# A change to a kernel

A Trainium2 kernel in Tile for eight cores. Each change is traced through the code before it is run; then its result is given, and at the end why.

## The inputs

From the reference program:

~~~python
kernel_name = 'mk_seq_preln_d1_jaxref_r8_4b14d4'
_drawn_inputs = setup_float32
def setup_float32(seed: int=0):
    np.random.seed(seed)
    _w = jnp.asarray
    def _L0_attn_setup():
        import jax, jax.numpy as jnp
        import numpy as np
        HEADS = 16
        def _fm(t):
            return jax.nn.elu(t) + 1.0
        key = jax.random.key(0)
        ks = jax.random.split(key, 9)
        B, N, D = (4, 1024, 128)
        s = 1.0 / np.sqrt(D)
        return {'x': jax.random.normal(ks[0], (B, N, D), dtype=jnp.float32), 'wq': jax.random.normal(ks[1], (D, D), dtype=jnp.float32) * s, 'bq': jnp.zeros((D,), dtype=jnp.float32), 'wk': jax.random.normal(ks[2], (D, D), dtype=jnp.float32) * s, 'bk': jnp.zeros((D,), dtype=jnp.float32), 'wv': jax.random.normal(ks[3], (D, D), dtype=jnp.float32) * s, 'bv': jnp.zeros((D,), dtype=jnp.float32), 'wo': jax.random.normal(ks[4], (D, D), dtype=jnp.float32) * s, 'bo': jnp.zeros((D,), dtype=jnp.float32)}
    _L0_attn_in = _L0_attn_setup()
    def _L0_ffn_setup():
        import jax, jax.numpy as jnp
        import numpy as np
        B, S, D, E, F = (2, 256, 128, 8, 512)
        key = jax.random.key(0)
        ks = jax.random.split(key, 4)
        return {'hidden_states': jax.random.normal(ks[0], (B, S, D), dtype=jnp.float32), 'Wr': jax.random.normal(ks[1], (D, E), dtype=jnp.float32) * (1.0 / np.sqrt(D)), 'W1': jax.random.normal(ks[2], (E, D, F), dtype=jnp.float32) * (1.0 / np.sqrt(D)), 'b1': jnp.zeros((E, F), dtype=jnp.float32), 'W2': jax.random.normal(ks[3], (E, F, D), dtype=jnp.float32) * (1.0 / np.sqrt(F)), 'b2': jnp.zeros((E, D), dtype=jnp.float32)}
    _L0_ffn_in = _L0_ffn_setup()
    _d = {'L0_attn_x': _L0_attn_in['x'], 'L0_attn_wq': _L0_attn_in['wq'], 'L0_attn_bq': _L0_attn_in['bq'], 'L0_attn_wk': _L0_attn_in['wk'], 'L0_attn_bk': _L0_attn_in['bk'], 'L0_attn_wv': _L0_attn_in['wv'], 'L0_attn_bv': _L0_attn_in['bv'], 'L0_attn_wo': _L0_attn_in['wo'], 'L0_attn_bo': _L0_attn_in['bo'], 'L0_ffn_Wr': _L0_ffn_in['Wr'], 'L0_ffn_W1': _L0_ffn_in['W1'], 'L0_ffn_b1': _L0_ffn_in['b1'], 'L0_ffn_W2': _L0_ffn_in['W2'], 'L0_ffn_b2': _L0_ffn_in['b2']}
    _x0 = _d['L0_attn_x']
    _d['L0_attn_x'] = jax.random.normal(jax.random.fold_in(jax.random.key(0), 1), (4, 512, 128), dtype=_x0.dtype)
    del _x0
    return _d
def setup_float32(seed=0):
    import zlib
    import numpy as np
    out = dict(_drawn_inputs(seed))
    spreads = {'L0_attn_bq': (0.0, 2.0),
     'L0_attn_bk': (0.0, 2.0),
     'L0_attn_bv': (0.0, 0.1),
     'L0_attn_bo': (0.0, 0.1),
     'L0_ffn_b1': (0.0, 0.314),
     'L0_ffn_b2': (0.0, 0.1)}
    factors = {}
    for name, (base, spread) in spreads.items():
        noise = np.random.default_rng([zlib.crc32(name.encode()), seed]).standard_normal(out[name].shape)
        drawn = base * np.exp(spread * noise) if base else spread * noise
        out[name] = jnp.asarray(drawn.astype(out[name].dtype))
    for name, factor in factors.items():
        out[name] = (out[name] * factor).astype(out[name].dtype)
    return out
def setup_inputs():
    return {k: jnp.asarray(v).astype(jnp.bfloat16) for k, v in setup_float32(0).items()}
~~~

## The kernel

This version passes the check below.

~~~python
from concourse import bass, libnrt, mybir
F32 = mybir.dt.float32
BF = mybir.dt.bfloat16
U32 = mybir.dt.uint32
I32 = mybir.dt.int32
ACT = mybir.ActivationFunctionType
ALU = mybir.AluOpType
AX = mybir.AxisListType
ENG = mybir.EngineType
CAP = 64
def input_shard_spec():
    return {"L0_attn_x": (("core_a", "core_b"), None, None)}
def kernel(tc, ins, outs):
    nc = tc.nc
    out = outs[0]
    W = {k.replace("L0_attn_", "").replace("L0_ffn_", ""): v[tuple(slice(None) for _ in v.shape)] for k, v in ins.items()}
    V, S, T, G, Y = nc.vector, nc.scalar, nc.tensor, nc.gpsimd, nc.sync
    with tc.sbuf_pool(name="sb", bufs=1) as sb, tc.psum_pool(name="ps", bufs=1) as ps:
        def st(shape, dt=BF, name=None):
            return sb.tile(shape, dt, name=name, tag=name)
        def bank(b, shape, name, dt=F32):
            return ps.tile(shape, dt, name=name, tag=f"b{b}")
        with tc.manual_schedule(engines={ENG.PE, ENG.Activation, ENG.DVE, ENG.Pool, ENG.SP}):
            body(tc, nc, W, V, S, T, G, Y, st, bank, out)
def body(tc, nc, W, V, S, T, G, Y, st, bank, out):
    xa = st([128, 4, 128], name="xa")
    wkvq = st([128, 384], name="wkvq")
    wr = st([128, 8], name="wr")
    wo = st([128, 128], name="wo")
    bo = st([128, 1], name="bo")
    w1 = st([128, 8, 512], name="w1")
    w2 = st([128, 8, 512], name="w2")
    bkq = st([128, 256], name="bkq")
    b1 = st([128, 512], name="b1")
    b2 = st([128, 128], name="b2")
    row = st([128, 2, 8], name="row")
    vb1 = st([128, 256], name="vb1")
    Y.dma_start(out=xa[:], in_=W["x"][0].rearrange("(p j) d -> p j d", j=4))
    S.dma_start(out=wkvq[:, 0:128], in_=W["wk"])
    ones = st([128, 128], name="ones")
    eights = st([128, 128], name="eights")
    V.memset(ones[:], 1.0)
    V.memset(bkq[:], 0.0)
    V.memset(bkq[0:2, :], 1.0)
    V.memset(b1[:], 0.0)
    V.memset(b2[:], 0.0)
    ones4 = ones[:].unsqueeze(1).broadcast_to([128, 4, 128])
    Y.dma_start(out=bkq[0:1, 0:128], in_=W["bk"].unsqueeze(0))
    S.dma_start(out=wkvq[:, 256:384], in_=W["wq"])
    S.preload_act_table_set("natural_log_exp_and_others")
    Y.dma_start(out=bkq[0:1, 128:256], in_=W["bq"].unsqueeze(0))
    Y.dma_start(out=wo[:], in_=W["wo"])
    Y.dma_start(out=wr[:], in_=W["Wr"])
    Y.dma_start(out=wkvq[:, 128:256], in_=W["wv"])
    Y.dma_start(out=b1[0:8, :], in_=W["b1"])
    Y.dma_start(out=b2[0:8, :], in_=W["b2"])
    Y.dma_start(out=w1[:], in_=W["W1"].rearrange("e d f -> d e f"))
    Y.dma_start(out=w2[:], in_=W["W2"].rearrange("e (p c) d -> p e (c d)", c=4))
    epsc = st([128, 1], F32, name="epsc")
    epsz = st([128, 1], F32, name="epsz")
    neg1 = st([128, 1], F32, name="neg1")
    V.memset(epsc[:], 1e-5)
    V.memset(neg1[:], -1.0)
    V.memset(epsz[:], 1e-6)
    CW = st([128, 272], name="CW")
    C, ident = CW[:, 0:128], CW[:, 128:256]
    G.affine_select(ident, ones[:], [[-1, 128]], ALU.is_equal, 0.0, base=0, channel_multiplier=1)
    G.dma_start(out=vb1[:, 0:128], in_=W["bv"].unsqueeze(0).broadcast_to([128, 128]))
    G.dma_start(out=bo[:], in_=W["bo"].unsqueeze(1))
    hpl = G.partition_id() % 2
    G.memset(vb1[:, 128:256], 1.0)
    bm = st([128, 128], name="bm")
    bmt = st([128, 128], name="bmt")
    G.affine_select(bmt[:].rearrange("p (a b) -> p a b", b=8), ones[:].rearrange("p (a b) -> p a b", b=8),
                    [[-8, 16], [0, 8]], ALU.is_ge, 0.0, base=0, channel_multiplier=1)
    G.affine_select(bm[:].rearrange("p (a b) -> p a b", b=8), bmt[:].rearrange("p (a b) -> p a b", b=8),
                    [[8, 16], [0, 8]], ALU.is_ge, 0.0, base=7, channel_multiplier=-1)
    every = [st([128, 8, 128], name=f"every{t}") for t in range(2)]
    V.tensor_scalar(C, ident, 1.0 / 128, None, ALU.subtract)
    V.memset(eights[:], 8.0)
    def spin(b, n, k=4):
        warm = bank(b, [128, 512], f"warm{nc.next_id()}")
        for _ in range(n):
            T.matmul(warm[:, 0:128 * k], ones[:], ones4[:, 0:k, :], start=True, stop=True)
    pT = [bank((1, 5)[g], [128, 2, 128], f"pT{g}", BF) for g in range(2)]
    pcwk = bank(0, [128, 128], "pcwk")
    pbk = bank(2, [128, 128], "pbk")
    pcwv = bank(6, [128, 256], "pcwv")
    wc = st([128, 384], name="wc")
    bk1 = st([128, 128], F32, name="bk1")
    stt = st([128, 4, 6], F32, name="stt")
    mv = st([128, 4, 2], F32, name="mv")
    lnv = st([128, 4], F32, name="lnv")
    rs = st([128, 4], F32, name="rs")
    rso = st([128, 2], name="rso")
    xT = st([128, 4, 128], name="xT")
    xs = st([128, 4, 128], name="xs")
    xoT = st([128, 2, 128], name="xoT")
    u1 = st([128, 4, 128], F32, name="u1")
    ek = st([128, 4, 128], name="ek")
    kf = st([128, 4, 128], name="kf")
    spin(7, 5, 4)
    for j in range(2):
        T.transpose(pT[0][:, j, :], xa[:, j, :], ident)
    T.matmul(pcwk[:], C, wkvq[:, 0:128], start=True, stop=True)
    for j in range(2):
        T.transpose(pT[1][:, j, :], xa[:, 2 + j, :], ident)
    T.matmul(pbk[:], ones[:], bkq[:, 0:128], start=True, stop=True)
    spin(7, 1, 2)
    for j in range(4):
        V.bn_stats(stt[:, j, :], xa[:, j, :])
    for j in range(4):
        V.bn_aggr(mv[:, j, :], stt[:, j, :])
    V.tensor_copy(xT[:, 2:4, :], pT[1][:])
    S.copy(xT[:, 0:2, :], pT[0][:])
    S.copy(wc[:, 0:128], pcwk[:])
    S.activation(lnv[:], mv[:, :, 1], ACT.Ln, bias=epsc[:], scale=1.0)
    S.copy(bk1[:], pbk[:])
    S.activation(rs[:], lnv[:], ACT.Exp, scale=-0.5)
    pkk = [bank((3, 4)[g], [128, 2, 128], f"pkk{g}") for g in range(2)]
    for i in range(2):
        T.matmul(pkk[0][:, i, :], xT[:, i, :], wc[:, 0:128], start=True, stop=True)
    for i in range(2):
        T.matmul(pkk[1][:, i, :], xT[:, 2 + i, :], wc[:, 0:128], start=True, stop=True)
    T.matmul(pcwv[:, 128:256], C, wkvq[:, 256:384], start=True, stop=True)
    spin(7, 1, 4)
    G.tensor_copy(xoT[:], xT[:, bass.ds(hpl, 2, step=2), :])
    G.tensor_copy(rso[:], rs[:, bass.ds(hpl, 2, step=2)])
    def k_in(j):
        V.scalar_tensor_tensor(u1[:, j, :], pkk[j // 2][:, j % 2, :], rs[:, j:j + 1], bk1[:], ALU.mult, ALU.add)
    def k_exp(g):
        S.activation(ek[:, 2 * g:2 * g + 2, :], u1[:, 2 * g:2 * g + 2, :], ACT.Exp, bias=neg1[:], scale=1.0)
    def k_out(E, g):
        sl = slice(2 * g, 2 * g + 2)
        E.scalar_tensor_tensor(kf[:, sl, :], ek[:, sl, :], 1.0, u1[:, sl, :], ALU.min, ALU.max)
    def x_norm(j):
        G.tensor_scalar(xs[:, j, :], xa[:, j, :], rs[:, j:j + 1], None, ALU.mult)
    for j in range(4):
        k_in(j)
    for j in range(2, 4):
        x_norm(j)
    for j in range(2):
        S.activation(xs[:, j, :], xa[:, j, :], ACT.Copy, scale=rs[:, j:j + 1])
    k_exp(0)
    S.copy(wc[:, 256:384], pcwv[:, 128:256])
    k_exp(1)
    prs = bank(1, [128, 2, 128], "prs")
    pwT = bank(0, [128, 128], "pwT", BF)
    woT = st([128, 128], name="woT")
    pset = bank(2, [128, 8], "pset")
    xnT = st([128, 2, 128], name="xnT")
    pq = bank(5, [128, 2, 128], "pq")
    eq_ = st([128, 2, 128], name="eq_")
    qT = st([128, 2, 128], name="qT")
    WO = st([128, 264], name="WO")
    for t in range(2):
        T.matmul(prs[:, t, :], rso[:, t:t + 1].broadcast_to([128, 128]), ident, start=True, stop=True)
    T.matmul(pq[:], bkq[:, 128:256], ones4[:, 0:2, :], start=True, stop=False)
    T.matmul(pset[:], C, wr[:], start=True, stop=True)
    T.transpose(pwT[:], wo[:], ident)
    V.tensor_tensor(xnT[:], xoT[:], prs[:], ALU.mult)
    V.tensor_copy(CW[:, 256:264], pset[:])
    spin(7, 1, 4)
    T.matmul(pq[:], wc[:, 256:384], xnT[:], start=False, stop=True)
    T.matmul(pcwv[:, 0:128], C, wkvq[:, 128:256], start=True, stop=True)
    spin(7, 1, 1)
    k_out(V, 0)
    S.activation(eq_[:], pq[:], ACT.Exp, bias=neg1[:], scale=1.0)
    k_out(V, 1)
    V.tensor_tensor(CW[:, 264:272], pset[:], CW[:, 256:264], ALU.subtract)
    S.copy(woT[:], pwT[:])
    S.copy(wc[:, 128:256], pcwv[:, 0:128])
    V.scalar_tensor_tensor(qT[:], eq_[:], 1.0, pq[:], ALU.min, ALU.max)
    G.tensor_copy(WO[:, 128:256], wo[:])
    G.memset(row[:], 0.0)
    G.iota(row[0:1], [[0, 2], [1, 8]], base=-256, channel_multiplier=0, allow_small_or_imprecise_dtypes=True)
    io8 = st([128, 2, 8], U32, name="io8")
    G.iota(io8[:], [[0, 2], [1, 8]], base=0, channel_multiplier=0)
    up = st([128, 128], name="up")
    G.affine_select(up[:], eights[:], [[1, 128]], ALU.is_gt, 0.0, base=0, channel_multiplier=-1)
    ohs = st([128, 8, CAP], name="ohs")
    G.affine_select(ohs[:], ones[:, 0:CAP].unsqueeze(1).broadcast_to([128, 8, CAP]), [[1, 8], [0, CAP]], ALU.is_equal, 0.0,
                    base=0, channel_multiplier=-1)
    iosl = st([128, 8, CAP], name="iosl")
    G.iota(iosl[:], [[1, 8], [8, CAP]], base=-256, channel_multiplier=0, allow_small_or_imprecise_dtypes=True)
    iocol = st([128, 4], F32, name="iocol")
    G.iota(iocol[0:CAP, :], [[2, 4]], base=-256, channel_multiplier=8, allow_small_or_imprecise_dtypes=True)
    G.iota(iocol[CAP:128, :], [[2, 4]], base=-255, channel_multiplier=8, allow_small_or_imprecise_dtypes=True)
    pM = bank(7, [128, 128], "pM")
    pk0 = bank(4, [128, 128], "pk0")
    pk1 = bank(3, [128, 128], "pk1")
    MT = st([128, 128], name="MT")
    BD = st([128, 2, 128], name="BD")
    pset2 = bank(2, [128, 136], "pset2")
    for j in range(2):
        T.matmul(pM[:], xs[:, j, :], kf[:, j, :], start=(j == 0), stop=False)
    for i in range(2):
        T.matmul(pk1[:], kf[:, i, :], vb1[:, 128:256], start=(i == 0), stop=False)
    for i in range(2):
        T.matmul(pk0[:], kf[:, i, :], vb1[:, 0:128], start=(i == 0), stop=False)
    for j in range(2, 4):
        T.matmul(pM[:], xs[:, j, :], kf[:, j, :], start=False, stop=(j == 3))
    for i in range(2, 4):
        T.matmul(pk1[:], kf[:, i, :], vb1[:, 128:256], start=False, stop=(i == 3))
    for i in range(2, 4):
        T.matmul(pk0[:], kf[:, i, :], vb1[:, 0:128], start=False, stop=False)
    T.matmul(pset2[:, 0:128], woT[:], CW[:, 0:128], start=True, stop=True)
    T.matmul(pset2[:, 128:136], woT[:], CW[:, 256:264], start=True, stop=False)
    T.matmul(pset2[:, 128:136], woT[:], CW[:, 264:272], start=False, stop=True)
    S.copy(MT[:], pM[:])
    S.copy(WO[:, 0:128], pset2[:, 0:128])
    S.copy(WO[:, 256:264], pset2[:, 128:136])
    V.tensor_tensor(BD[:, 1, :], pk1[:], bm[:], ALU.mult)
    T.matmul(pk0[:], MT[:], wc[:, 128:256], start=False, stop=True)
    V.tensor_tensor(BD[:, 0, :], pk0[:], bm[:], ALU.mult)
    p2 = bank(0, [128, 2, 256], "p2")
    pl = bank(6, [128, 2, 8], "pl")
    lz = st([128, 2, 128], F32, name="lz")
    zz = st([128, 2, 128], F32, name="zz")
    sc = st([128, 2, 128], name="sc")
    bob = bo[:].broadcast_to([128, 128])
    pden = bank(5, [128, 2, 128], "pden")
    pnum = bank(1, [128, 2, 128], "pnum")
    for t in range(2):
        T.matmul(pden[:, t, :], BD[:, 1, :], qT[:, t, :], start=True, stop=True)
    for t in range(2):
        T.matmul(pnum[:, t, :], BD[:, 0, :], qT[:, t, :], start=True, stop=True)
    for t in range(2):
        S.activation(lz[:, t, :], pden[:, t, :], ACT.Ln, bias=epsz[:], scale=1.0)
    for t in range(2):
        S.activation(zz[:, t, :], lz[:, t, :], ACT.Exp, scale=-1.0)
    for t in range(2):
        T.matmul(p2[:, t, :], xoT[:, t, :], CW[:, 0:256], start=(t == 0), stop=False, skip_group_check=True)
    for t in range(2):
        T.matmul(pl[:, t, :], xoT[:, t, :], CW[:, 256:264], start=(t == 0), stop=False, skip_group_check=True)
        T.matmul(pl[:, t, :], xoT[:, t, :], CW[:, 264:272], start=False, stop=False, skip_group_check=True)
    for t in range(2):
        T.matmul(p2[:, t, :], bob, CW[:, 0:256], start=False, stop=False, skip_group_check=True)
        T.matmul(pl[:, t, :], bob, CW[:, 256:264], start=False, stop=False, skip_group_check=True)
        T.matmul(pl[:, t, :], bob, CW[:, 264:272], start=False, stop=False, skip_group_check=True)
    spin(4, 1, 4)
    pcm = bank(7, [128, 24], "pcm")
    T.matmul(pcm[:, 0:16], ones[:], row[:].rearrange("p a b -> p (a b)"), start=True, stop=False, skip_group_check=True)
    for t in range(2):
        V.tensor_tensor(sc[:, t, :], pnum[:, t, :], zz[:, t, :], ALU.mult)
    for t in range(2):
        T.matmul(pl[:, t, :], sc[:, t, :], WO[:, 256:264], start=False, stop=True, skip_group_check=True)
        T.matmul(p2[:, t, :], sc[:, t, :], WO[:, 0:256], start=False, stop=True, skip_group_check=True)
    sq = st([128, 2, 128], name="sq")
    ssq = st([128, 2], F32, name="ssq")
    ln2 = st([128, 2], F32, name="ln2")
    rn2 = st([128, 2], F32, name="rn2")
    hr = st([128, 2], F32, name="hr")
    l8 = st([128, 2, 8], F32, name="l8")
    ix = st([128, 2, 8], U32, name="ix")
    eqn = st([128, 2, 8], name="eqn")
    dl = st([128, 2, 8], F32, name="dl")
    vj = st([128, 2, 8], F32, name="vj")
    v = st([128, 2], F32, name="v")
    vb = st([128, 2], name="vb")
    x2c = st([128, 2, 128], name="x2c")
    x2g = st([128, 2, 128], F32, name="x2g")
    identF = st([128, 128], F32, name="identF")
    G.tensor_copy(identF[:], ident)
    P = [st([128, 2, 4, CAP], name=f"P{q}") for q in range(2)]
    PT = st([128, 4, 2, 128], name="PT")
    spin(4, 2, 4)
    for t in range(2):
        S.activation(sq[:, t, :], p2[:, t, 0:128], ACT.Square, accum_out=ssq[:, t:t + 1])
    for t in range(2):
        V.max(l8[:, t, :], pl[:, t, :])
    for t in range(2):
        V.max_index(ix[:, t, :], l8[:, t, :], pl[:, t, :])
    V.tensor_tensor(eqn[:], io8[:], ix[:, :, 0:1].broadcast_to([128, 2, 8]), ALU.is_equal)
    V.tensor_copy(x2c[:], p2[:, :, 0:128])
    T.matmul(pcm[:, 0:8], up[:], eqn[:, 0, :], start=False, stop=True, skip_group_check=True)
    T.matmul(pcm[:, 8:16], up[:], eqn[:, 1, :], start=False, stop=False, skip_group_check=True)
    T.matmul(pcm[:, 8:16], eights[:], eqn[:, 0, :], start=False, stop=True, skip_group_check=True)
    T.matmul(pcm[:, 16:24], eights[:], eqn[:, 0, :], start=False, stop=False, skip_group_check=True)
    T.matmul(pcm[:, 16:24], eights[:], eqn[:, 1, :], start=False, stop=True, skip_group_check=True)
    S.activation(ln2[:], ssq[:], ACT.Ln, bias=epsc[:], scale=1.0 / 128)
    S.activation(rn2[:], ln2[:], ACT.Exp, scale=-0.5)
    S.preload_act_table_set("gelu_and_others")
    for t in range(2):
        V.scalar_tensor_tensor(vj[:, t, :], pcm[:, 8 * t:8 * t + 8], 1.0, eqn[:, t, :], ALU.mult, ALU.mult, accum_out=v[:, t:t + 1])
    for q in range(2):
        for t in range(2):
            V.tensor_scalar(P[q][:, t], iosl[:, 4 * q:4 * q + 4, :], v[:, t:t + 1], rn2[:, t:t + 1], ALU.is_equal, ALU.mult)
    G.tensor_copy(vb[:], v[:])
    pre = [bank(b, [128, 2, 4, CAP], f"pre{b}") for b in (4, 2, 3)]
    def hidden_bias(i, dst):
        for k in range(2):
            c = 2 * (i % 2) + k
            T.matmul(dst[:, k], b1[:, c::4], ohs[:, 4 * (i // 2):4 * (i // 2) + 4, :], start=(k == 0), stop=False, skip_group_check=True)
    def hidden(i, dst, src):
        for k in range(2):
            c = 2 * (i % 2) + k
            for j in range(4):
                e = 4 * (i // 2) + j
                T.matmul(dst[:, k, j, :], w1[:, e, c::4], src[:, e, :], start=False, stop=True, skip_group_check=True)
    def slot_bias(dst, firsts):
        for g in range(4):
            T.matmul(dst[g], ohs[:, 2 * g:2 * g + 2, :].rearrange("p a b -> p (a b)"), b2[:],
                     start=(g in firsts), stop=False, skip_group_check=True)
    def project(q, dst, src, c):
        for j in range(4):
            e = 4 * q + j
            T.matmul(dst[e // 2][CAP * (e % 2):CAP * (e % 2) + CAP, :], src[:, c, j, :], w2[:, e, 128 * c:128 * c + 128],
                     start=False, stop=(c == 3), skip_group_check=True)
    for i in range(3):
        hidden_bias(i, pre[i])
    pg = [bank((5, 1)[q], [128, 4, CAP], f"pg{q}") for q in range(2)]
    xe = st([128, 8, CAP], name="xe")
    for q in range(2):
        for t in range(2):
            T.matmul(pg[q][:], x2c[:, t, :], P[q][:, t], start=(t == 0), stop=(t == 1))
    pvr = bank(7, [128, 2, 128], "pvr")
    cm = st([128, 1], F32, name="cm")
    flag = st([1, 1], I32, name="flag")
    ALLE = (ENG.PE, ENG.Activation, ENG.DVE, ENG.Pool, ENG.SP)
    regs = nc.alloc_registers("passes", engines=ALLE)
    reg = {r.engine: r for r in regs}
    def load_flag(e):
        nc.reg_load(reg[e], flag[0:1, 0:1])
    V.tensor_copy(xe[:, 0:4, :], pg[0][:])
    S.copy(xe[:, 4:8, :], pg[1][:])
    V.tensor_tensor(dl[:], pl[:], l8[:, :, 0:1].broadcast_to([128, 2, 8]), ALU.subtract)
    V.tensor_scalar(hr[:], rn2[:], 0.5, None, ALU.mult)
    V.tensor_tensor(dl[:], dl[:], hr[:].unsqueeze(2).broadcast_to([128, 2, 8]), ALU.mult)
    V.tensor_reduce(cm[:], pcm[:, 16:24], AX.X, ALU.max)
    V.tensor_copy(flag[:], cm[0:1, :])
    load_flag(ENG.Pool)
    load_flag(ENG.SP)
    pre.append(bank(6, [128, 2, 4, CAP], "pre6"))
    for t in range(2):
        T.matmul(pvr[:, t, :], vb[:, t:t + 1].broadcast_to([128, 128]), ident, start=True, stop=True)
    th = st([128, 2, 8], F32, name="th")
    S.activation(th[:], dl[:], ACT.Tanh)
    for t in range(2):
        G.memset(every[t][:], 0.0)
    h = [st([128, 4, 4, CAP], name=f"h{q}") for q in range(2)]
    osb = st([128, 4, 128], name="osb")
    poA = bank(5, [128, 2, 128], "poA")
    poB = [bank((1, 4)[g], [128, 128], f"poB{g}") for g in range(2)]
    po = [poA[:, 0, :], poA[:, 1, :], poB[0][:], poB[1][:]]
    for i in range(4):
        if i == 3:
            hidden_bias(3, pre[3])
        hidden(i, pre[i], xe)
        if i < 3:
            S.activation(h[i // 2][:, 2 * (i % 2):2 * (i % 2) + 2], pre[i][:], ACT.Gelu)
        if i == 1:
            load_flag(ENG.Activation)
    for k in range(2):
        S.activation(h[1][:, 2 + k], pre[3][:, k], ACT.Gelu)
    slot_bias(po, (0, 2, 3))
    for c in range(4):
        project(0, po, h[0], c)
    es = st([128, 2], F32, name="es")
    ta = st([128, 2, 8], F32, name="ta")
    tb = st([128, 2, 8], F32, name="tb")
    pmx = st([128, 2], F32, name="pmx")
    vr = st([128, 2, 128], name="vr")
    def match(g, dst, codes):
        V.tensor_scalar(dst[:, g], codes[:], iocol[:, g:g + 1], None, ALU.is_equal)
    V.tensor_copy(vr[:], pvr[:])
    V.tensor_scalar(ta[:], th[:], -1.0, 1.0, ALU.mult, ALU.add)
    match(0, PT, vr)
    V.reciprocal(ta[:], ta[:])
    match(1, PT, vr)
    load_flag(ENG.DVE)
    V.scalar_tensor_tensor(tb[:], th[:], 1.0, ta[:], ALU.add, ALU.mult)
    match(2, PT, vr)
    V.tensor_reduce(es[:], tb[:], AX.X, ALU.add)
    match(3, PT, vr)
    V.reciprocal(pmx[:], es[:])
    for t in range(2):
        V.tensor_scalar(x2g[:, t, :], p2[:, t, 128:256], es[:, t:t + 1], None, ALU.mult)
    V.tensor_copy(osb[:, 0:2, :], poA[:])
    y = st([128, 2, 128], name="y")
    yp = [bank((0, 7)[t], [128, 128], f"yp{t}") for t in range(2)]
    def combine(q, dst, tokens, slots):
        for t in range(2):
            for g in (2 * q, 2 * q + 1):
                T.matmul(dst[t][:], tokens[:, g, t, :], slots[:, g, :], start=False, stop=(g == 3), skip_group_check=True)
    for c in range(3):
        project(1, po, h[1], c)
    for t in range(2):
        T.matmul(yp[t][:], identF[:], x2g[:, t, :], start=True, stop=False, skip_group_check=True)
    project(1, po, h[1], 3)
    combine(0, yp, PT, osb)
    S.copy(osb[:, 3, :], po[3])
    V.tensor_copy(osb[:, 2, :], po[2])
    combine(1, yp, PT, osb)
    load_flag(ENG.PE)
    fv = nc.snap(regs, min_val=0, max_val=8 * 256)
    vq = st([128, 2], F32, name="vq")
    vlo = st([128, 2], F32, name="vlo")
    vqb = st([128, 2], name="vqb")
    def more():
        V.tensor_scalar(vq[:], vq[:], -8.0 * CAP, None, ALU.add)
        V.tensor_scalar(vlo[:], vq[:], -256.0, -2048.0, ALU.is_lt, ALU.mult)
        V.tensor_tensor(vqb[:], vq[:], vlo[:], ALU.add)
        for q in range(2):
            for t in range(2):
                V.tensor_scalar(P[q][:, t], iosl[:, 4 * q:4 * q + 4, :], vq[:, t:t + 1], rn2[:, t:t + 1], ALU.is_equal, ALU.mult)
        xe2 = st([128, 8, CAP], name="xe2")
        pg2 = bank(2, [128, 8, CAP], "pg2")
        for q in range(2):
            for t in range(2):
                T.matmul(pg2[:, 4 * q:4 * q + 4, :], x2c[:, t, :], P[q][:, t], start=(t == 0), stop=(t == 1))
        V.tensor_copy(xe2[:], pg2[:])
        h2 = [st([128, 4, 4, CAP], name=f"h2{q}") for q in range(2)]
        for i in range(4):
            pr = bank((3, 6)[i % 2], [128, 2, 4, CAP], f"pr{i}")
            hidden_bias(i, pr)
            hidden(i, pr, xe2)
            S.activation(h2[i // 2][:, 2 * (i % 2):2 * (i % 2) + 2], pr[:], ACT.Gelu)
        PT2 = st([128, 4, 2, 128], name="PT2")
        vr2 = st([128, 2, 128], name="vr2")
        pv2 = bank(2, [128, 2, 128], "pv2")
        for t in range(2):
            T.matmul(pv2[:, t, :], vqb[:, t:t + 1].broadcast_to([128, 128]), ident, start=True, stop=True)
        V.tensor_copy(vr2[:], pv2[:])
        for g in range(4):
            match(g, PT2, vr2)
        po2 = bank(3, [128, 4, 128], "po2")
        pos = [po2[:, g, :] for g in range(4)]
        slot_bias(pos, (0,))
        for q in range(2):
            for c in range(4):
                project(q, pos, h2[q], c)
        osb2 = st([128, 4, 128], name="osb2")
        V.tensor_copy(osb2[:], po2[:])
        for q in range(2):
            combine(q, yp, PT2, osb2)
    with tc.If(fv > 8 * CAP):
        V.tensor_copy(vq[:], v[:])
        with tc.For_i(1, (fv + (8 * CAP - 1)) // (8 * CAP), 1):
            more()
    V.tensor_scalar(y[:, 0, :], yp[0][:], pmx[:, 0:1], None, ALU.mult)
    S.activation(y[:, 1, :], yp[1][:], ACT.Copy, scale=pmx[:, 1:2])
    with tc.collective(replica_groups=[list(range(8))], shared_outs=[every[0][:], every[1][:]], sems=2) as cc:
        for arm in tc.SwitchCoreId([ENG.Pool]):
            r = arm.logical % 8
            root = libnrt.PhysicalAddress.from_phys(
                libnrt.logical_to_physical_core_id(arm.logical - r, arm.node_id_4), node_id=arm.node_id_4)
            mask = libnrt.get_dma_mask_from_physical(arm.pa.phys, root.phys)
            for t in range(2):
                cc.remote_dma(every[t][:, r, :], y[:, t, :], remote_sem=cc.sems[t], pid=root.pnc,
                              routing_id=root.rid, dma_engine_mask=mask)
            if r == 0:
                for t in range(2):
                    cc.wait_inc(cc.sems[t], 96, acquire=[every[t][:]])
    for t in range(2):
        Y.dma_start(out=out.rearrange("b (p t h) d -> t p b (h d)", h=2, t=2)[t],
                    in_=every[t][:].rearrange("p (b h) d -> p b (h d)", h=2))
~~~

## The check

Each version is built for the chip and then run in the instruction-level simulator with its race detector on. The run must end, and the outputs must be finite and agree with the reference within bounds. A version can fail by a data race, a semaphore race, a deadlock, NaN or inf, wrong values, a read of memory that it has not written, or a refusal by the build. The simulator fills memory that was never written with NaN and refuses most reads of bytes that still belong to an earlier tile. Tile gives a tile its slot at its first write; tiles of one tag take their slots in the order in which the code first writes them, while other ready work may be reordered; a deadlock over slots is found when the kernel is built.

## Change 1, to the kernel above

~~~diff
--- before.py
+++ after.py
@@ -62,6 +62,8 @@
     V.memset(epsc[:], 1e-5)
     V.memset(neg1[:], -1.0)
     V.memset(epsz[:], 1e-6)
+    capb = st([128, 1], F32, name="capb")
+    V.memset(capb[:], -8.0 * CAP)
     CW = st([128, 272], name="CW")
     C, ident = CW[:, 0:128], CW[:, 128:256]
     G.affine_select(ident, ones[:], [[-1, 128]], ALU.is_equal, 0.0, base=0, channel_multiplier=1)
@@ -214,7 +216,9 @@
     T.matmul(pk0[:], MT[:], wc[:, 128:256], start=False, stop=True)
     V.tensor_tensor(BD[:, 0, :], pk0[:], bm[:], ALU.mult)
     p2 = bank(0, [128, 2, 256], "p2")
-    pl = bank(6, [128, 2, 8], "pl")
+    plv = bank(6, [128, 16 + 256], "plv")
+    pl = plv[:, 0:16].rearrange("p (t e) -> p t e", t=2)
+    pvr = plv[:, 16:272].rearrange("p (t n) -> p t n", t=2)
     lz = st([128, 2, 128], F32, name="lz")
     zz = st([128, 2, 128], F32, name="zz")
     sc = st([128, 2, 128], name="sc")
@@ -249,6 +253,7 @@
     sq = st([128, 2, 128], name="sq")
     ssq = st([128, 2], F32, name="ssq")
     ln2 = st([128, 2], F32, name="ln2")
+    over = st([128, 1], F32, name="over")
     rn2 = st([128, 2], F32, name="rn2")
     hr = st([128, 2], F32, name="hr")
     l8 = st([128, 2, 8], F32, name="l8")
@@ -259,7 +264,7 @@
     v = st([128, 2], F32, name="v")
     vb = st([128, 2], name="vb")
     x2c = st([128, 2, 128], name="x2c")
-    x2g = st([128, 2, 128], F32, name="x2g")
+    x2s = st([128, 2, 128], F32, name="x2s")
     identF = st([128, 128], F32, name="identF")
     G.tensor_copy(identF[:], ident)
     P = [st([128, 2, 4, CAP], name=f"P{q}") for q in range(2)]
@@ -272,14 +277,16 @@
     for t in range(2):
         V.max_index(ix[:, t, :], l8[:, t, :], pl[:, t, :])
     V.tensor_tensor(eqn[:], io8[:], ix[:, :, 0:1].broadcast_to([128, 2, 8]), ALU.is_equal)
-    V.tensor_copy(x2c[:], p2[:, :, 0:128])
+    V.tensor_tensor(dl[:], pl, l8[:, :, 0:1].broadcast_to([128, 2, 8]), ALU.subtract)
     T.matmul(pcm[:, 0:8], up[:], eqn[:, 0, :], start=False, stop=True, skip_group_check=True)
     T.matmul(pcm[:, 8:16], up[:], eqn[:, 1, :], start=False, stop=False, skip_group_check=True)
     T.matmul(pcm[:, 8:16], eights[:], eqn[:, 0, :], start=False, stop=True, skip_group_check=True)
     T.matmul(pcm[:, 16:24], eights[:], eqn[:, 0, :], start=False, stop=False, skip_group_check=True)
     T.matmul(pcm[:, 16:24], eights[:], eqn[:, 1, :], start=False, stop=True, skip_group_check=True)
     S.activation(ln2[:], ssq[:], ACT.Ln, bias=epsc[:], scale=1.0 / 128)
+    S.copy(x2c[:], p2[:, :, 0:128])
     S.activation(rn2[:], ln2[:], ACT.Exp, scale=-0.5)
+    S.activation(sq[:, 0, 0:8], pcm[:, 16:24], ACT.Relu, bias=capb[:], scale=1.0, accum_out=over[:])
     S.preload_act_table_set("gelu_and_others")
     for t in range(2):
         V.scalar_tensor_tensor(vj[:, t, :], pcm[:, 8 * t:8 * t + 8], 1.0, eqn[:, t, :], ALU.mult, ALU.mult, accum_out=v[:, t:t + 1])
@@ -298,10 +305,11 @@
             for j in range(4):
                 e = 4 * (i // 2) + j
                 T.matmul(dst[:, k, j, :], w1[:, e, c::4], src[:, e, :], start=False, stop=True, skip_group_check=True)
-    def slot_bias(dst, firsts):
-        for g in range(4):
-            T.matmul(dst[g], ohs[:, 2 * g:2 * g + 2, :].rearrange("p a b -> p (a b)"), b2[:],
-                     start=(g in firsts), stop=False, skip_group_check=True)
+    def slot_bias(dst, g0, firsts):
+        for k in range(len(dst)):
+            g = g0 + k
+            T.matmul(dst[k], ohs[:, 2 * g:2 * g + 2, :].rearrange("p a b -> p (a b)"), b2[:],
+                     start=(k in firsts), stop=False, skip_group_check=True)
     def project(q, dst, src, c):
         for j in range(4):
             e = 4 * q + j
@@ -309,94 +317,41 @@
                      start=False, stop=(c == 3), skip_group_check=True)
     for i in range(3):
         hidden_bias(i, pre[i])
+    poA = bank(7, [128, 2, 128], "poA")
+    slot_bias((poA[:, 0, :], poA[:, 1, :]), 0, (0,))
     pg = [bank((5, 1)[q], [128, 4, CAP], f"pg{q}") for q in range(2)]
     xe = st([128, 8, CAP], name="xe")
     for q in range(2):
         for t in range(2):
             T.matmul(pg[q][:], x2c[:, t, :], P[q][:, t], start=(t == 0), stop=(t == 1))
-    pvr = bank(7, [128, 2, 128], "pvr")
-    cm = st([128, 1], F32, name="cm")
-    flag = st([1, 1], I32, name="flag")
+    for t in range(2):
+        T.matmul(pvr[:, t, :], vb[:, t:t + 1].broadcast_to([128, 128]), ident, start=False, stop=True, skip_group_check=True)
     ALLE = (ENG.PE, ENG.Activation, ENG.DVE, ENG.Pool, ENG.SP)
-    regs = nc.alloc_registers("passes", engines=ALLE)
-    reg = {r.engine: r for r in regs}
-    def load_flag(e):
-        nc.reg_load(reg[e], flag[0:1, 0:1])
+    regs = nc.alloc_registers("over", engines=ALLE)
+    for r in regs:
+        nc.reg_load(r, over[0:1, 0:1].bitcast(I32))
     V.tensor_copy(xe[:, 0:4, :], pg[0][:])
     S.copy(xe[:, 4:8, :], pg[1][:])
-    V.tensor_tensor(dl[:], pl[:], l8[:, :, 0:1].broadcast_to([128, 2, 8]), ALU.subtract)
     V.tensor_scalar(hr[:], rn2[:], 0.5, None, ALU.mult)
     V.tensor_tensor(dl[:], dl[:], hr[:].unsqueeze(2).broadcast_to([128, 2, 8]), ALU.mult)
-    V.tensor_reduce(cm[:], pcm[:, 16:24], AX.X, ALU.max)
-    V.tensor_copy(flag[:], cm[0:1, :])
-    load_flag(ENG.Pool)
-    load_flag(ENG.SP)
-    pre.append(bank(6, [128, 2, 4, CAP], "pre6"))
-    for t in range(2):
-        T.matmul(pvr[:, t, :], vb[:, t:t + 1].broadcast_to([128, 128]), ident, start=True, stop=True)
     th = st([128, 2, 8], F32, name="th")
-    S.activation(th[:], dl[:], ACT.Tanh)
-    for t in range(2):
-        G.memset(every[t][:], 0.0)
-    h = [st([128, 4, 4, CAP], name=f"h{q}") for q in range(2)]
-    osb = st([128, 4, 128], name="osb")
-    poA = bank(5, [128, 2, 128], "poA")
-    poB = [bank((1, 4)[g], [128, 128], f"poB{g}") for g in range(2)]
-    po = [poA[:, 0, :], poA[:, 1, :], poB[0][:], poB[1][:]]
-    for i in range(4):
-        if i == 3:
-            hidden_bias(3, pre[3])
-        hidden(i, pre[i], xe)
-        if i < 3:
-            S.activation(h[i // 2][:, 2 * (i % 2):2 * (i % 2) + 2], pre[i][:], ACT.Gelu)
-        if i == 1:
-            load_flag(ENG.Activation)
-    for k in range(2):
-        S.activation(h[1][:, 2 + k], pre[3][:, k], ACT.Gelu)
-    slot_bias(po, (0, 2, 3))
-    for c in range(4):
-        project(0, po, h[0], c)
     es = st([128, 2], F32, name="es")
     ta = st([128, 2, 8], F32, name="ta")
     tb = st([128, 2, 8], F32, name="tb")
     pmx = st([128, 2], F32, name="pmx")
     vr = st([128, 2, 128], name="vr")
-    def match(g, dst, codes):
-        V.tensor_scalar(dst[:, g], codes[:], iocol[:, g:g + 1], None, ALU.is_equal)
-    V.tensor_copy(vr[:], pvr[:])
-    V.tensor_scalar(ta[:], th[:], -1.0, 1.0, ALU.mult, ALU.add)
-    match(0, PT, vr)
-    V.reciprocal(ta[:], ta[:])
-    match(1, PT, vr)
-    load_flag(ENG.DVE)
-    V.scalar_tensor_tensor(tb[:], th[:], 1.0, ta[:], ALU.add, ALU.mult)
-    match(2, PT, vr)
-    V.tensor_reduce(es[:], tb[:], AX.X, ALU.add)
-    match(3, PT, vr)
-    V.reciprocal(pmx[:], es[:])
-    for t in range(2):
-        V.tensor_scalar(x2g[:, t, :], p2[:, t, 128:256], es[:, t:t + 1], None, ALU.mult)
-    V.tensor_copy(osb[:, 0:2, :], poA[:])
-    y = st([128, 2, 128], name="y")
-    yp = [bank((0, 7)[t], [128, 128], f"yp{t}") for t in range(2)]
-    def combine(q, dst, tokens, slots):
-        for t in range(2):
-            for g in (2 * q, 2 * q + 1):
-                T.matmul(dst[t][:], tokens[:, g, t, :], slots[:, g, :], start=False, stop=(g == 3), skip_group_check=True)
-    for c in range(3):
-        project(1, po, h[1], c)
-    for t in range(2):
-        T.matmul(yp[t][:], identF[:], x2g[:, t, :], start=True, stop=False, skip_group_check=True)
-    project(1, po, h[1], 3)
-    combine(0, yp, PT, osb)
-    S.copy(osb[:, 3, :], po[3])
-    V.tensor_copy(osb[:, 2, :], po[2])
-    combine(1, yp, PT, osb)
-    load_flag(ENG.PE)
-    fv = nc.snap(regs, min_val=0, max_val=8 * 256)
     vq = st([128, 2], F32, name="vq")
     vlo = st([128, 2], F32, name="vlo")
     vqb = st([128, 2], name="vqb")
+    left = st([1, 1], I32, name="left")
+    def match(g, dst, codes):
+        V.tensor_scalar(dst[:, g], codes[:], iocol[:, g:g + 1], None, ALU.is_equal)
+    def gate():
+        V.tensor_scalar(ta[:], th[:], -1.0, 1.0, ALU.mult, ALU.add)
+        V.reciprocal(ta[:], ta[:])
+        V.scalar_tensor_tensor(tb[:], th[:], 1.0, ta[:], ALU.add, ALU.mult)
+        V.tensor_reduce(es[:], tb[:], AX.X, ALU.add)
+        V.reciprocal(pmx[:], es[:])
     def more():
         V.tensor_scalar(vq[:], vq[:], -8.0 * CAP, None, ALU.add)
         V.tensor_scalar(vlo[:], vq[:], -256.0, -2048.0, ALU.is_lt, ALU.mult)
@@ -405,40 +360,96 @@
             for t in range(2):
                 V.tensor_scalar(P[q][:, t], iosl[:, 4 * q:4 * q + 4, :], vq[:, t:t + 1], rn2[:, t:t + 1], ALU.is_equal, ALU.mult)
         xe2 = st([128, 8, CAP], name="xe2")
-        pg2 = bank(2, [128, 8, CAP], "pg2")
+        pg2 = bank(5, [128, 8, CAP], "pg2")
         for q in range(2):
             for t in range(2):
                 T.matmul(pg2[:, 4 * q:4 * q + 4, :], x2c[:, t, :], P[q][:, t], start=(t == 0), stop=(t == 1))
         V.tensor_copy(xe2[:], pg2[:])
         h2 = [st([128, 4, 4, CAP], name=f"h2{q}") for q in range(2)]
         for i in range(4):
-            pr = bank((3, 6)[i % 2], [128, 2, 4, CAP], f"pr{i}")
+            pr = bank((1, 5)[i % 2], [128, 2, 4, CAP], f"pr{i}")
             hidden_bias(i, pr)
             hidden(i, pr, xe2)
             S.activation(h2[i // 2][:, 2 * (i % 2):2 * (i % 2) + 2], pr[:], ACT.Gelu)
         PT2 = st([128, 4, 2, 128], name="PT2")
         vr2 = st([128, 2, 128], name="vr2")
-        pv2 = bank(2, [128, 2, 128], "pv2")
+        pv2 = bank(1, [128, 2, 128], "pv2")
         for t in range(2):
             T.matmul(pv2[:, t, :], vqb[:, t:t + 1].broadcast_to([128, 128]), ident, start=True, stop=True)
         V.tensor_copy(vr2[:], pv2[:])
         for g in range(4):
             match(g, PT2, vr2)
-        po2 = bank(3, [128, 4, 128], "po2")
+        po2 = bank(5, [128, 4, 128], "po2")
         pos = [po2[:, g, :] for g in range(4)]
-        slot_bias(pos, (0,))
+        slot_bias(pos, 0, (0,))
         for q in range(2):
             for c in range(4):
                 project(q, pos, h2[q], c)
         osb2 = st([128, 4, 128], name="osb2")
         V.tensor_copy(osb2[:], po2[:])
-        for q in range(2):
-            combine(q, yp, PT2, osb2)
-    with tc.If(fv > 8 * CAP):
+        yp2 = bank(1, [128, 2, 128], "yp2")
+        for t in range(2):
+            for g in range(4):
+                T.matmul(yp2[:, t, :], PT2[:, g, t, :], osb2[:, g, :], start=(g == 0), stop=(g == 3))
+        yg2 = st([128, 2, 128], name="yg2")
+        for t in range(2):
+            V.tensor_scalar(yg2[:, t, :], yp2[:, t, :], pmx[:, t:t + 1], None, ALU.mult)
+        for t in range(2):
+            T.matmul(p2[:, t, 128:256], ident, yg2[:, t, :], start=False, stop=True, skip_group_check=True)
+    fv = nc.snap(regs, min_val=0, max_val=2**31 - 1)
+    with tc.If(fv > 0):
+        S.activation(th[:], dl[:], ACT.Tanh)
+        gate()
+        V.tensor_copy(left[:], over[0:1, :])
         V.tensor_copy(vq[:], v[:])
-        with tc.For_i(1, (fv + (8 * CAP - 1)) // (8 * CAP), 1):
+        lv = nc.values_load(left[0:1, 0:1], min_val=1, max_val=8 * 256)
+        with tc.For_i(0, (lv + (8 * CAP - 1)) // (8 * CAP), 1):
             more()
-    V.tensor_scalar(y[:, 0, :], yp[0][:], pmx[:, 0:1], None, ALU.mult)
+    S.activation(th[:], dl[:], ACT.Tanh)
+    for t in range(2):
+        G.memset(every[t][:], 0.0)
+    pre.append(bank(6, [128, 2, 4, CAP], "pre6"))
+    h = [st([128, 4, 4, CAP], name=f"h{q}") for q in range(2)]
+    osb = st([128, 4, 128], name="osb")
+    poB = [bank((5, 1)[g], [128, 128], f"poB{g}") for g in range(2)]
+    po = [poA[:, 0, :], poA[:, 1, :], poB[0][:], poB[1][:]]
+    for i in range(4):
+        if i == 3:
+            hidden_bias(3, pre[3])
+        hidden(i, pre[i], xe)
+        if i < 3:
+            S.activation(h[i // 2][:, 2 * (i % 2):2 * (i % 2) + 2], pre[i][:], ACT.Gelu)
+    for k in range(2):
+        S.activation(h[1][:, 2 + k], pre[3][:, k], ACT.Gelu)
+    slot_bias(po[2:4], 2, (0, 1))
+    for c in range(4):
+        project(0, po, h[0], c)
+    V.tensor_copy(vr[:], pvr)
+    V.tensor_scalar(ta[:], th[:], -1.0, 1.0, ALU.mult, ALU.add)
+    match(0, PT, vr)
+    V.reciprocal(ta[:], ta[:])
+    match(1, PT, vr)
+    V.scalar_tensor_tensor(tb[:], th[:], 1.0, ta[:], ALU.add, ALU.mult)
+    V.tensor_copy(x2s[:, 0, :], p2[:, 0, 128:256])
+    V.tensor_reduce(es[:], tb[:], AX.X, ALU.add)
+    match(2, PT, vr)
+    V.reciprocal(pmx[:], es[:])
+    V.tensor_scalar(x2s[:, 1, :], p2[:, 1, 128:256], es[:, 1:2], None, ALU.mult)
+    match(3, PT, vr)
+    V.tensor_copy(osb[:, 0:2, :], poA[:])
+    y = st([128, 2, 128], name="y")
+    yp = [bank((4, 2)[t], [128, 128], f"yp{t}") for t in range(2)]
+    for c in range(3):
+        project(1, po, h[1], c)
+    T.matmul(yp[1][:], identF[:], x2s[:, 1, :], start=True, stop=False, skip_group_check=True)
+    project(1, po, h[1], 3)
+    for q in range(2):
+        for t in range(2):
+            for g in (2 * q, 2 * q + 1):
+                T.matmul(yp[t][:], PT[:, g, t, :], osb[:, g, :], start=(g == 0 and t == 0), stop=(g == 3), skip_group_check=True)
+    S.copy(osb[:, 3, :], po[3])
+    V.tensor_copy(osb[:, 2, :], po[2])
+    V.scalar_tensor_tensor(y[:, 0, :], yp[0][:], pmx[:, 0:1], x2s[:, 0, :], ALU.mult, ALU.add)
     S.activation(y[:, 1, :], yp[1][:], ACT.Copy, scale=pmx[:, 1:2])
     with tc.collective(replica_groups=[list(range(8))], shared_outs=[every[0][:], every[1][:]], sems=2) as cc:
         for arm in tc.SwitchCoreId([ENG.Pool]):
~~~

### Trace

1. The hunks in order.
 - `capb`: a new [128,1] F32 tile, set by `V.memset(capb[:], -8.0 * CAP)`, that is -512.
 - `plv`: one bank-6 tile of 272 fp32 columns, holding `pl` (0:16) and `pvr` (16:272).
 - `over` is added, and `x2g` becomes `x2s`.
 - `dl` moves up, and the `x2c` copy moves from Vector to Scalar.
 - A Relu with `accum_out=over[:]` replaces the max and flag path.
 - `slot_bias` gains `g0`, and `poA` moves to bank 7 and is biased early.
 - The register load reads `over` on all five engines.
 - The `If` moves ahead of the main expert pass. Its banks become 1 and 5, and it adds into `p2`.
 - The main pass follows: `poB` on banks 5 and 1, `yp` on banks 4 and 2, and a new final combine with its `osb` copies.

2. Is `plv` legal for its bank? 272 * 4 = 1088 bytes, under 2048. `pl` receives `start=(t == 0)`, whose first matmul clears the bits of the whole bank, as the Trainium skill's PSUM page describes. Later writes to columns 16:272 use `start=False`, find their bits clear and overwrite, since nothing wrote those columns in between. `pvr` therefore holds the codes alone, one matmul per t on disjoint columns.

3. Does `over` mean what the branch needs? `pcm[:, 16:24]` gets `eights` times both `eqn` halves, so each column is 8 * count. The `row` matmul touches only 0:16, and its start cleared the bits of 16:24. Relu(8*count - 512) summed over eight experts is positive exactly when some count exceeds 64. `capb` is written near the top by Vector. The fp32 bits of a nonnegative value, read as I32, are 0 or positive, so `fv > 0` agrees. Inside, `left` holds the sum of the excesses, at least the largest one, so ceil(left/512) passes are enough. An excess of 8 gives one trip, and any surplus trip matches no code.

4. Who writes `dl` and `x2c` before their readers? `V.tensor_tensor(dl[:], pl, l8...)` follows `V.max`, then `hr` scales it in place, then Tanh reads it. `S.copy(x2c[:], p2[:, :, 0:128])` precedes the `pg` matmuls in the code. Scalar reading PSUM into SBUF is legal, and Tile makes the edges.

5. Bank 7: `pcm` must be released before `poA` takes the slot. The last readers of `pcm` are the two `vj` instructions and the Relu, all written before `slot_bias((poA[:, 0, :], poA[:, 1, :]), 0, (0,))`. Only k = 0 starts, and the second half is then overwritten through clear bits. No cycle here.

6. Bank 6 is less plain. `hidden_bias(3, pre[3])` at i = 3 first writes `pre6`, while `V.tensor_copy(vr[:], pvr)` stands later in the code and still reads `plv`. Can that be a cycle? The tensor queue stops at i = 3 until Vector has read `pvr`. That Vector copy needs only the `pvr` matmuls, issued long before, and Vector's earlier work needs nothing after i = 3. The release can therefore be reached while the tensor queue is held. Nothing printed shows the allocator refusing this, though a small doubt about the build remains.

7. The branch: banks 5 and 1 go `pg` to `pg2`, `pr0`, `pr1` and onward, ending in `po2` and `yp2`. The readers of `pg` are the two `xe` copies, before the branch. In a trip, `pr0` sits on bank 1 and `pr1` on bank 5, after `pg2` has been copied to `xe2`. `gate()` gives `pmx` before `more()` uses it. `p2[:, t, 128:256]` is accumulated with `start=False` on bits set by the earlier residual matmuls, so `yg2` is added. The arithmetic closes.

8. The ends of the two token tiles. For t = 1, identF * (p2 * es) enters `yp[1]`, later scaled by `pmx`. For t = 0, `x2s[:, 0, :]` is plain `p2`, added after scaling by `pmx`. Both give residual plus gated expert output. `yp[0]` starts at g = 0 through `start=(g == 0 and t == 0)`, and `yp[1]` starts through the identity matmul. Its bank 4 and 2 predecessors are `pre4` and `pre2`, read by Gelu before.

9. Who fills the four quarters of `osb` before the combine? The writers, all of them:
 - `V.tensor_copy(osb[:, 0:2, :], poA[:])`, before the loop, covering g = 0 and 1.
 - `S.copy(osb[:, 3, :], po[3])`, after the loop.
 - `V.tensor_copy(osb[:, 2, :], po[2])`, after the loop.
 
 The loop by hand: q = 0, t = 0 reads g = 0 and 1, and t = 1 the same, all written. q = 1, t = 0 reads `osb[:, 2, :]` and `osb[:, 3, :]`, then t = 1 reads them again. At this point in the code neither quarter has a writer. In the old code the two copies stood between `combine(0, ...)` and `combine(1, ...)`.

10. Could dependency tracking save it? Tile tracks a read against earlier accesses in the traced order. For quarters 2 and 3 there is no earlier write, so the edge formed is write-after-read: the copies wait for the matmuls. The copies are thus held behind the very reads that need them, on every schedule. The tag `osb` is used once with `bufs=1` and has not been filled elsewhere. Those 2 * 128 bf16 columns per partition were never written when the tensor engine streams them.

11. What follows: the simulator fills such bytes with NaN, so the contraction gives NaN in all of `yp[0]` and `yp[1]`, then in `y`. The path runs on every core, since the combine is outside the `If`.

12. The rest, briefly: the collective is as before, and `every` is cleared by Pool ahead of the collective.

13. Weighing: the bank-6 order in step 6 is a possible concern that closes with `V.tensor_copy(vr[:], pvr)` needing only earlier work. The `osb` read of quarters 2 and 3 is certain. The forecast is a failure by reading memory never written. The same fault would appear as NaN if the read itself were not reported.

Verdict before the run: it reads memory that it has not written, or goes out of bounds (chance of passing: 3 in 100).

### Result

The version read memory that it had not written, or went out of bounds.

~~~text
concourse.bass_interp.WorkerFailure: Worker process crashed during simulation: 1 (exit code 1), 2 (exit code 1), 3 (exit code 1), 4 (exit code 1), 5 (exit code 1), 6 (exit code 1), 7 (exit code 1), 8 (exit code 1)
Worker 1 raised RuntimeError: Attempt to read data for sbuf tensor osb_621 (id: 96) accessed memory that's uninitialized
(The other workers' errors are in this exception's `raised`, and on stderr.)
~~~

## Trying a fix

Steps 9 and 10 found this: the message's uninitialized `osb_621` (id 96), reported by worker 1, is `osb`, whose quarters 2 and 3 the combine at q = 1 reads before their copies. The repair places both copies between the halves, so q = 0 still needs only quarters 0 and 1.

~~~diff
--- before.py
+++ after.py
@@ -445,9 +445,10 @@
     project(1, po, h[1], 3)
     for q in range(2):
+        if q == 1:
+            S.copy(osb[:, 3, :], po[3])
+            V.tensor_copy(osb[:, 2, :], po[2])
         for t in range(2):
             for g in (2 * q, 2 * q + 1):
                 T.matmul(yp[t][:], PT[:, g, t, :], osb[:, g, :], start=(g == 0 and t == 0), stop=(g == 3), skip_group_check=True)
-    S.copy(osb[:, 3, :], po[3])
-    V.tensor_copy(osb[:, 2, :], po[2])
     V.scalar_tensor_tensor(y[:, 0, :], yp[0][:], pmx[:, 0:1], x2s[:, 0, :], ALU.mult, ALU.add)
     S.activation(y[:, 1, :], yp[1][:], ACT.Copy, scale=pmx[:, 1:2])
~~~

All four quarters of `osb` then have a writer before their first read, and Tile makes the q = 1 matmuls wait for both copies. The copies need only the projections, all issued before the combine, so no cycle arises and no space is added. A fault hidden behind the crash, in the branch adding into `p2` or in the final values, remains possible, but the arithmetic recounts correctly. Chance of passing: 88 in 100.

The patched version passed the check.

The run confirms that filling both quarters before the q = 1 matmuls is enough, and no second fault showed; the patched version was not run on a chip. It cures the fault and gives up no part of the change, and the q = 0 matmuls need not wait for the moved copies. Placing the copies ahead of the loop would also mend it. The pass does not show whether the `If` branch was taken.

## Why change 1 failed

A tile slice must have a writer ahead of its first read in the traced order, because Tile makes a read wait only for writes that come before it there. The order follows from how Tile tracks accesses, and the refusal from the stated check. Before the change, both copies stood between `combine(0, yp, PT, osb)` and `combine(1, yp, PT, osb)`; the change put them after the whole loop that replaced the two calls.

A chip would be harmed too (not run): by the code, the matmuls would take whatever bytes lie in those 256 columns, and `y` would be wrong.

The trace in hindsight. The forecast was right. Steps 9 and 10 decided it, and they hold.

Step 6 left a "small doubt about the build"; the run got as far as simulation, so the build did accept that order. The arithmetic of steps 3, 7 and 8 was not settled by the failing run. The patched version keeps those lines and meets the check, which bears on the branch only if it was taken. Step 11's NaN was not reached, since the read itself was refused.

To carry over. When a change folds two calls of a helper into one loop, check that every copy that stood between the two calls still precedes the reads of the slices it fills.
